# A change to a kernel

A Trainium2 kernel in raw Bass. Each change is traced through the code before it is run; then its result is given, and at the end why.

## The inputs

From the reference program:

~~~python
kernel_name = 'mk_gnn_ffn_d2_gnn_r8_2f459b'
~~~

The reference program's inputs, by name, type and shape:

~~~text
x: float32 [6250, 256]
src: int32 [200000]
dst: int32 [200000]
L0_gnn_W: float32 [256, 256]
L0_gnn_attn_l: float32 [4, 64]
L0_gnn_attn_r: float32 [4, 64]
L0_gnn_bias: float32 [256]
L0_ffn_gate_w: float32 [256, 8]
L0_ffn_gate_b: float32 [8]
L0_ffn_w1: float32 [8, 256, 1024]
L0_ffn_b1: float32 [8, 1024]
L0_ffn_w2: float32 [8, 1024, 256]
L0_ffn_b2: float32 [8, 256]
L1_gnn_W0: float32 [256, 256]
L1_gnn_b0: float32 [256]
L1_gnn_g0: float32 [256]
L1_gnn_bt0: float32 [256]
L1_gnn_W1: float32 [256, 256]
L1_gnn_b1: float32 [256]
L1_gnn_g1: float32 [256]
L1_gnn_bt1: float32 [256]
L1_ffn_Wr: float32 [256, 8]
L1_ffn_br: float32 [8]
L1_ffn_ln_g: float32 [8, 256]
L1_ffn_ln_b: float32 [8, 256]
L1_ffn_W1: float32 [8, 256, 1024]
L1_ffn_b1: float32 [8, 1024]
L1_ffn_W2: float32 [8, 1024, 256]
L1_ffn_b2: float32 [8, 256]
~~~

## The kernel

This version passes the check below. Parts that the changes do not touch are left out, as marked.

~~~python
import math
from contextlib import ExitStack
import numpy as np
import concourse.bass as bass
from concourse import mybir
F32 = mybir.dt.float32
I32 = mybir.dt.int32
BF16 = mybir.dt.bfloat16
F16 = mybir.dt.float16
F32R = mybir.dt.float32r
ALU = mybir.AluOpType
ACT = mybir.ActivationFunctionType
AX_X = mybir.AxisListType.X
RMAX = bass.bass_isa.ReduceOp.max
P = 128
D = 256
KC = D // P
N = 6250
NT = math.ceil(N / P)
LAST = N - (NT - 1) * P
TB = 7
# ... lines 22 to 24 left out
HEADS = 4
HD = D // HEADS
E = 200000
EB = 256
NB = math.ceil(E / EB)
NBP = NB + 2
UN = 16
GS = 8
# ... lines 33 to 42 stand in the diff
GW = D + HEADS
MW = GW + 1
# ... lines 45 to 59 left out
ARENA = 30720
VB = 2048
NVB = NBP * EB // VB
VT = math.ceil((N + (E - 1) // VB) / P)
# ... lines 64 to 69 left out
WG = math.ceil(NW / P)
UW = 4
UNITS = NW // UW
# ... lines 73 to 76 left out
BCOL = BK * P
OR = 16
PG = 4
LB = 8
KB = 2
AT = NT * P
# ... lines 83 to 88 left out
NC = NT // CT
CW = CT * P
assert NC * CT == NT and NC % 2 == 1
def wait(eng, sem, value):
    if isinstance(value, int) and value <= 0:
        return
    eng.wait_ge(sem, value)
def rolled(eng, count, body):
    body(0)
    with eng.Fori(1, count) as i:
        body(i)
class Chain:
    def __init__(self, eng, sem):
        self.eng, self.sem, self.n = eng, sem, 0
    def __call__(self, ins):
        self.n += 1
        ins.then_inc(self.sem, 1)
        self.eng.wait_ge(self.sem, self.n)
def build(nc, x, src, dst, g0_w, g0_al, g0_ar, g0_bias, f0_gw, f0_gb, f0_w1, f0_b1, f0_w2, f0_b2,
          g1_w0, g1_b0, g1_g0, g1_bt0, g1_w1, g1_b1, g1_g1, g1_bt1, f1_wr, f1_br, f1_lg, f1_lb,
          f1_w1, f1_b1, f1_w2, f1_b2, out):
    src_pad = nc.dram_tensor("src_pad", [NBP * EB], I32).ap()
# ... lines 111 to 116 stand in the diff
    edge_rows = nc.dram_tensor("edge_rows", [NKEPT * EB, AW], F32).ap()
    expert_flat = nc.dram_tensor("expert_in", [P * ZROW], F32).ap()
# ... lines 119 to 121 left out
    with ExitStack() as ctx:
        ctx.enter_context(nc.allow_non_contiguous_dma(reason="a few short index and bias loads"))
        def sb(name, shape, dt=F32):
            return ctx.enter_context(nc.sbuf_tensor(name, shape, dt))
        taken = []
        def sem(name):
            taken.append(nc.alloc_semaphore(name=name))
            return taken[-1]
# ... lines 130 to 133 left out
        psum_all = ctx.enter_context(nc.psum_tensor("banks", [P, 8 * 512], F32))
        psum = [psum_all[:, i * 512:(i + 1) * 512] for i in range(8)]
# ... lines 136 to 138 left out
        arena = sb("arena", [P, ARENA])
        used = [0]
        def room(width):
            used[0] += width
# ... lines 143 to 148 stand in the diff
        got = room(GS * 2 * AW).rearrange("p (u j n) -> p u j n", u=GS, j=2)
        msg = room(RB * 2 * AW).rearrange("p (u j n) -> p u j n", u=RB, j=2)
# ... lines 151 to 163 left out
        w2_sb = arena[:, 0:W2W].rearrange("p (e c d) -> p e c d", e=NE, c=FC)
        w1_ring = arena[:, W2W:W2W + 2 * KC * FF].rearrange("p (s c f) -> p s c f", s=2, c=KC)
# ... lines 166 to 172 stand in the diff
        wgcn_at = ARENA - KC * D
        lists_end = used[0]
# ... lines 175 to 180 left out
        iota_n = sb("iota_n", [P, P])
        rings = sb("rings", [P, TB * (D + AW)])
        y_ring = rings[:, 0:TB * D].rearrange("p (t d) -> p t d", t=TB)
# ... lines 184 to 190 stand in the diff
        y_out = rings[:, y_at:y_at + 2 * D].rearrange("p (s d) -> p s d", s=2)
        y_near = rings[:, y_at + 2 * D:y_at + 3 * D]
# ... lines 193 to 212 left out
        small = sb("small", [P, 64])
# ... lines 214 to 219 left out
        slot = sb("slot", [P, 4, NT], I32)
        number = sb("number", [P, NT])
# ... lines 222 to 228 stand in the diff
        ident16 = sb("ident16", [P, P], BF16)
        tri16 = sb("tri16", [P, P], BF16)
# ... lines 231 to 237 stand in the diff
            return a[:, bass.ds(v, 1)]
        k_c, k_x, k_pad, k_stats = sem("k_c"), sem("k_x"), sem("k_pad"), sem("k_stats")
        with nc.Block() as block:
# ... lines 241 to 267 left out
            def _(sp):
# ... lines 269 to 276 left out
                while done < rowsp:
                    n = min(P, rowsp - done)
                    lo = E + 4 * done
                    for to, c in ((src_pad, 0), (dst_pad, 4)):
                        sp.dma_start(to[lo:lo + 4 * n].rearrange("(a b) -> a b", b=4),
# ... lines 282 to 289 stand in the diff
            def tmp(width):
                at[0] += width
# ... lines 292 to 298 left out
            trow = both[0:1, 0:BCOL]
# ... lines 300 to 303 left out
            wnum, wlow, pstart = tmp(WG), tmp(WG), tmp(WG)
            pcol, wcol, ccol, lowcol, c4 = (tmp(BK) for _ in range(5))
# ... lines 306 to 312 stand in the diff
            tmp(GS * EB + GS * 2 * AW)
            msg_at = at[0]
# ... lines 315 to 319 left out
            ind = tmp(WG * BCOL // 2).bitcast(BF16).rearrange("p (g n) -> p g n", g=WG)
# ... lines 321 to 464 left out
                                                    ).then_inc(g_, 16)
                    pool.wait_ge(g_, 32 * BK)
# ... lines 467 to 472 stand in the diff
                    link(dve.tensor_tensor(by_pair(rel), by_pair(rel),
                                           lowcol.unsqueeze(2).broadcast_to([P, BK, CH]), ALU.subtract))
# ... lines 475 to 484 left out
                    mark["pairs"] = link.n
# ... lines 486 to 491 stand in the diff
                        dve.tensor_scalar((kcols16, bcols16)[a][:, k * P:(k + 1) * P], psum[n % 8][:, 0:P], 16384.0, None,
# ... lines 493 to 502 left out
                clear = sem("clear")
# ... lines 504 to 512 left out
                def fill_dve(dve):
                        dve.wait_ge(t_, 2 * BK)
                        for p in range(BP):
                            if p % LB == 0:
                                if p >= OR:
                                    dve.wait_ge(done, (p - OR + LB) // PG)
                                dve.tensor_tensor(oh_b[:, p // LB % (OR // LB), :, :], lanes16,
                                                  bcols16[:, p:p + LB].unsqueeze(1).broadcast_to([P, P, LB]), ALU.is_equal)
                            if p % KB == 0:
                                last = dve.tensor_tensor(oh_k[:, p // KB % (OR // KB), :, :], keys16,
                                                         kcols16[:, p:p + KB].unsqueeze(1).broadcast_to([P, KEYS, KB]),
                                                         ALU.is_equal)
                                if p % LB == LB - KB:
# ... lines 526 to 532 stand in the diff
                            if p % 16 == 0:
                                at_ = load_many(mybir.EngineType.PE, ptab, p, 16, 0, 7 * 512 + UNITS,
                                                "a bank masked to 7 << 9, in a leading step with a count of 1 to UNITS under it")
                            bank = at_[p % 16]
                            if p % PG == 0:
# ... lines 538 to 540 left out
                                if p % LB == 0:
                                    pe.wait_ge(hot, p // LB + 1)
# ... lines 543 to 550 left out
                def fill_act(act):
# ... lines 552 to 559 left out
                        for u in range(UNITS):
# ... lines 561 to 569 left out
                            if u + UR < UNITS:
                                act.wait_ge(copied, u + 1)
                                act.copy(unit(u), blank.unsqueeze(1).broadcast_to([P, UW, KEYS])).then_inc(zeroed, 1)
                            if j == 0 and t:
                                store(t - 1)
                        store(VT - 1)
# ... lines 576 to 600 stand in the diff
                    body(0)
# ... lines 602 to 611 stand in the diff
                            pool.indirect_dma_start(out=got[:, r, j, :], out_offset=None, in_=table0,
# ... lines 613 to 615 left out
                def fetch_edges(pool):
                        for n in range(NKEPT):
                            turn, r = divmod(n, GS)
                            i, k = divmod(n, len(KEPT))
                            wait(pool, s_st[r], 16 * turn)
# ... lines 621 to 628 left out
                def keep_sp(sp):
                        for n in range(NKEPT):
                            turn, r = divmod(n, GS)
                            sp.wait_ge(s_keep[r], 32 * (turn + 1))
                            sp.dma_start(edge_rows[n * EB:(n + 1) * EB, :].rearrange("(j p) d -> p j d", p=P),
                                         got[:, r, :, :]).then_inc(s_st[r], 16)
                        for r in range(GS):
                            sp.wait_ge(s_st[r], 16 * stores[r])
                def walk_sp(sp):
                        def load(i, u):
                            wait(sp, s_m, UN * i + u - GS + 1)
# ... lines 640 to 685 stand in the diff
                            wait(dve, s_den, UN * i + u - RB + 1)
                            dve.tensor_reduce(zsum, banks_e[u].rearrange("p j k h -> p j h k"), AX_X,
                                              ALU.add).then_inc(s_c, 1)
                        def score_left(i, u):
                            zsum = zt[:, u % RB, :, :]
                            dve.wait_ge(s_c, 2 * (UN * i + u) + 1)
                            if u in KEPT:
                                dve.wait_ge(s_ld[u], 16 * (i + 1))
                            else:
                                dve.wait_ge(s_g[u], 32 * (i + 1))
                            dve.tensor_tensor(zsum, zsum, got[:, u % GS, :, D:AW], ALU.add).then_inc(s_c, 1)
                        def score_max(i, u):
                            dve.wait_ge(s_c, 2 * (UN * i + u) + 2)
                            dve.tensor_tensor(zt[:, u % RB, :, 0:4], zt[:, u % RB, :, 0:4], zt[:, u % RB, :, 4:8],
# ... lines 700 to 788 stand in the diff
                    def _(dve):
# ... lines 790 to 813 left out
        cooked = acc_flat[:, 0:2 * PCH * EB].rearrange("p (a k e) -> p a k e", a=2, k=PCH)
# ... lines 815 to 820 left out
        trow = acc_flat[0:1, base + 8:base + 8 + PCOL]
        ind = acc_flat[:, base + 8 + PCOL:base + 8 + 2 * PCOL]
        trow2 = acc_flat[0:1, base + 8 + PCOL:base + 8 + PCOL + PAIRS + 4]
        b2 = base + 8 + 2 * PCOL
        pcol = acc_flat[:, b2:b2 + PCH]
        tcol = acc_flat[:, b2 + 8:b2 + 8 + PCH]
        bcol = acc_flat[:, b2 + 16:b2 + 16 + PCH]
# ... lines 828 to 834 stand in the diff
        zero_to = expert_flat[0:P * zspan].rearrange("(p c) -> p c", p=P)
        count_sp, count_rows, count_dve, count_pe, fetch_pairs, attend_and_count = count_plan()
        with nc.Block() as block:
            @block.sync
            def _(sp):
                sp.dma_start(last_i.rearrange("a (b c) -> a b c", c=1),
                             dst_pad.rearrange("(a b c) -> a b c", a=1, c=EB)[:, :, EB - 1:EB]).then_inc(q_in, 16)
# ... lines 842 to 844 left out
                sp.dma_start(xres[0:LAST, NT - 1, :], x[(NT - 1) * P:N, :]).then_inc(k_x, 16)
# ... lines 846 to 851 stand in the diff
                sp.wait_ge(k_x, 16 * ((NT - 1) // 8 + 1))
# ... lines 853 to 872 left out
            def _(dve):
# ... lines 874 to 887 left out
                dve.wait_ge(q_pe, 2)
                link(dve.tensor_copy(tcol, psum[2][:, 0:PCH]))
                link(dve.tensor_tensor(bcol, pcol, tcol, ALU.subtract))
                link(dve.tensor_scalar(bidx, bcol, float(NBP - 1), None, ALU.min))
                link(dve.tensor_scalar(lowcol, tcol, float(P), None, ALU.mult))
# ... lines 893 to 914 stand in the diff
                            n = (2 * k + a) * 2 + j
                            dve.wait_ge(q_pe, 3 + n)
                            dve.tensor_copy(to.rearrange("p (c j) -> p j c", j=2)[:, j, k * P:(k + 1) * P],
                                            psum[n % 8][:, 0:P]).then_inc(q_t, 1)
            @block.tensor
            def _(pe):
                pe.wait_ge(q_v, 1)
# ... lines 922 to 924 left out
                last.then_inc(q_pe, 1)
                pe.wait_ge(q_v, 6)
# ... lines 927 to 929 left out
                for h in range(2):
                    last = pe.matmul(psum[3 + h][0:1, 0:PCOL // 2], tile_one[0:NT, 0:1],
# ... lines 932 to 938 stand in the diff
                            n = (2 * k + a) * 2 + j
                            if n >= 8:
                                pe.wait_ge(q_t, n - 7)
                            pe.transpose(psum[n % 8][:, 0:P], cooked[:, a, k, j * P:(j + 1) * P],
                                         ident[:, :]).then_inc(q_pe, 1)
        def row_stats(tag, sync=None, landed=None, made=None):
            s_st, s_v, s_sq = sem(tag + "_st"), sem(tag + "_v"), sem(tag + "_sq")
# ... lines 946 to 975 left out
        def project(tag, width, w_sb, rows_of, evac, load, n_load, before=None, n_before=0, store=None, gather=None):
            s = {n: sem(tag + "_" + n) for n in ("w", "y", "t", "yt", "f", "e", "b", "q", "h", "n")}
# ... lines 978 to 1061 left out
                    def turn(i, u):
                        k = i * TB + u
                        pe.wait_ge(s["y"], k + 1)
                        wait(pe, s["yt"], k - 1)
                        for c in range(KC):
                            last = pe.transpose(psum[TURN[u]][:, c * P:(c + 1) * P],
                                                cols(y_ring[:, u, :], c), ident[:, :])
                        last.then_inc(s["t"], 1)
# ... lines 1070 to 1077 left out
                    def body(i):
                        for u in range(TB):
                            turn(i, u)
                            if u:
                                product(i, u - 1)
                            elif not (isinstance(i, int) and i == 0):
                                product(i - 1, TB - 1)
# ... lines 1085 to 1091 left out
                sem(tag + "_" + n) for n in ("bias", "pe", "v", "r", "c", "acc", "blank", "wiped",
                                             "k", "d", "s", "sq", "first", "mean", "clear"))
            wipe_to = expert_flat.rearrange("(p i j c) -> p i j c", p=P, i=VT // 2, j=4)
            s_a = [sem(f"{tag}_a{c}") for c in range(NC)]
            o_cv, o_used, o_h = (sem(tag + "_" + n) for n in ("cv", "used", "h"))
# ... lines 1097 to 1102 left out
            def steps(eng, body):
                body(0)
                body(1)
                with eng.Fori(2, half) as i:
                    body(i)
# ... lines 1108 to 1154 left out
                    def body(i):
                        for u in range(2):
                            tile(i, u)
# ... lines 1158 to 1161 left out
                    def widen(t, u, c):
                        act.wait_ge(s_a[c], 16 * t + 16)
                        wait(act, o_used, NC * t + c - 1)
                        w = (u + c) % 2
                        act.copy(a_wide[:, w * CW:(w + 1) * CW], a_ring[:, c, :]).then_inc(o_cv, 1)
# ... lines 1167 to 1174 left out
                    def body(i):
                        for u in range(2):
                            t = 2 * i + u
                            early = isinstance(t, int)
                            for c in range(NC):
                                widen(t, u, c)
                                if c == 1 and not (early and t < 1):
                                    upper_sum(t - 1, 1 - u)
                                if c == 5 and not (early and t < 2):
                                    squares_of(t - 2, u)
# ... lines 1185 to 1247 left out
        def own_peaks():
# ... lines 1249 to 1256 left out
            with nc.Block() as block:
# ... lines 1258 to 1273 left out
                def _(dve):
                    def pair(n, own_, t):
                        at = [1]
                        def link(ins):
                            ins.then_inc(f_v, 1)
                            at[0] += 1
                            dve.wait_ge(f_v, ops * n + at[0])
# ... lines 1281 to 1300 left out
                    with dve.If(is_wide(dve)):
# ... lines 1302 to 1304 left out
                        with dve.Fori(0, STEPS) as i:
                            for w in range(UN // 4):
                                word = dve.value_load(tpack[0:1, bass.ds(UN // 4 * i + w, 1)],
                                                      min_val=0, max_val=(1 << 24) - 1)
# ... lines 1309 to 1312 left out
                def _(pe):
                    with pe.If(is_wide(pe)):
                        with pe.Fori(0, PAIRS) as n:
                            pe.wait_ge(f_v, ops * n + 4 + 2 * HEADS)
                            for j in range(2):
# ... lines 1318 to 1324 stand in the diff
                sp.dma_start(attn[:, a, :], v.rearrange("h d -> (h d)").partition_broadcast(P)).then_inc(s, 16)
        def build_gat(dve, s):
# ... lines 1327 to 1482 left out
                sem(tag + "_" + n) for n in ("w", "w2", "keep", "y", "t", "yt", "f", "v", "a", "hit", "pre", "row",
                                             "slot", "bn", "var", "root", "ln"))
# ... lines 1485 to 1523 left out
                    def weights(e):
                        sp.dma_start(w2_sb[:, e, :, :], w2[e].rearrange("(c k) d -> k c d", c=FC)).then_inc(s_w2, 16)
# ... lines 1526 to 1593 left out
                    def turn(t):
                        g, u = divmod(t, TB)
                        pe.wait_ge(s_y, t + 1)
                        wait(pe, s_yt, t - 2)
                        for c in range(KC):
                            last = pe.transpose(cols(psum[t % 3], c), cols(gate_rows(g, u), c), ident[:, :])
                        last.then_inc(s_t, 1)
# ... lines 1601 to 1784 left out
                sem(tag + "_" + n) for n in ("w", "b", "bt", "t", "x", "h", "hm", "y", "yo", "go", "p", "c", "k"))
# ... lines 1786 to 1794 left out
            def steps(eng, body):
                body(0)
                with eng.Fori(1, half - 1) as i:
                    body(i)
                body(half - 1)
# ... lines 1800 to 1812 left out
                    def load(k, u):
                        r = sp.value_load(tile_r[0:1, bass.ds(k, 1)], min_val=0, max_val=NE * RT1)
                        wait(sp, s_p, k - 1)
                        sp.dma_start(x_in[:, u, :], expert_in[bass.ds(r * P, P), :]).then_inc(s_in[u], 16)
# ... lines 1817 to 1825 left out
                    def body(i):
                        for u in range(2):
                            k = 2 * i + u
                            if not (isinstance(k, int) and k + 2 >= tiles):
                                load(k + 2, u)
                                load_w1(k + 2, u)
# ... lines 1832 to 1877 left out
                        def link(ins):
                            ins.then_inc(s_c, 1)
                            at[0] += 1
                            dve.wait_ge(s_c, links * k + at[0])
# ... lines 1882 to 1907 left out
                    def body(i):
                        for u in range(2):
                            k = 2 * i + u
                            if not last_(k):
                                rows_in(k + 1, 1 - u)
                            if not first(k):
                                rows_out(k - 1, 1 - u)
                            if not last_(k):
                                keep(k + 1, 1 - u)
# ... lines 1917 to 1944 left out
                    def turn(k, u):
                        pe.wait_ge(s_in[u], 8 * (k - u) + 16)
                        wait(pe, s_x, k - 1)
                        for c in range(KC):
                            last = pe.transpose(cols(psum[4 + u], c), cols(x_in[:, u, :], c), ident[:, :])
                        last.then_inc(s_t, 1)
# ... lines 1951 to 1973 left out
                    def body(i):
                        for u in range(2):
                            k = 2 * i + u
                            e = None if first(k) else expert(k - 1)
                            layer1(k, u)
                            if not last_(k):
                                turn(k + 1, 1 - u)
                            if not first(k):
                                layer2(k - 1, 1 - u, e)
# ... lines 1983 to 1985 left out
            def load(sp, s):
                sp.dma_start(wgcn, w.rearrange("(c k) n -> k c n", c=KC)).then_inc(s, 16)
# ... lines 1988 to 2006 left out
            s_m, s_v, s_sq = (sem(tag + "_" + n) for n in ("m", "v", "sq"))
# ... lines 2008 to 2074 left out
~~~

## The check

Each version is built for the chip and then run in the instruction-level simulator with its race detector on. The run must end, and the outputs must be finite and agree with the reference within bounds. A version can fail by a data race, a semaphore race, a deadlock, NaN or inf, wrong values, a read of memory that it has not written, or a refusal by the build. The simulator fills memory that was never written with NaN and refuses most reads of bytes that still belong to an earlier tile.

## Change 1, to the kernel above

~~~diff
--- before.py
+++ after.py
@@ -33,10 +33,13 @@
 RB = 4
 PAIRS = math.ceil((NB + NT - 1) / UN) * UN
 STEPS = PAIRS // UN
+HALF = PAIRS // 2
+TR = 8
+NS = 4
 KEPT = (0, 2, 5, 7, 9, 12, 14)
 LIVE = tuple(u for u in range(UN) if u not in KEPT)
 NKEPT = len(KEPT) * STEPS
-assert UN % GS == 0 and GS % RB == 0
+assert UN % GS == 0 and GS % RB == 0 and UN % (2 * NS) == 0
 PCH = math.ceil(PAIRS / P)
 PCOL = PCH * P
 AW = 264
@@ -111,6 +114,7 @@
     dst_pad = nc.dram_tensor("dst_pad", [NBP * EB], I32).ap()
     src_cols = nc.dram_tensor("src_cols", [P, PCOL * 2], I32).ap()
     dst_cols = nc.dram_tensor("dst_cols", [P, PCOL * 2], F32).ap()
+    near_rows = nc.dram_tensor("near_rows", [PAIRS * EB], F16).ap()
     table0 = nc.dram_tensor("table0", [NT * P, AW], F32).ap()
     counts = nc.dram_tensor("counts", [VT * P, AT], F16).ap()
     x_kept = nc.dram_tensor("x_kept", [(NT + 1) * P, D], F32).ap()
@@ -143,6 +147,7 @@
             return arena[:, used[0] - width:used[0]]
         acc_flat = room(NT * AW)
         acc = acc_flat.rearrange("p (t d) -> p t d", t=NT)
+        acc_x = room(AW)
         src_sb = room(PCOL * 2).bitcast(I32)
         dst_sb = room(PCOL * 2)
         onehot = room(GS * EB).rearrange("p (u j n) -> p u j n", u=GS, j=2)
@@ -166,7 +171,7 @@
         b2_bc = arena[:, W2W + 2 * KC * FF:W2W + 2 * KC * FF + NE * D]
         send_at = W2W + 2 * KC * FF + NE * D
         assert send_at + 2 * 2 * TB * RW <= ARENA
-        zeros_at = NT * AW + 4 * PCOL + GS * EB + 2 * GS * AW + 2 * RB * AW + P
+        zeros_at = (NT + 1) * AW + 4 * PCOL + GS * EB + 2 * GS * AW + 2 * RB * AW + P
         parts = nc.alloc_sbuf_tensor_at("parts", [P, NT * 2 * D], F32R, offset=arena_at).ap()
         ring_at = NT * 2 * D
         a_ring = arena[:, ring_at:ring_at + AT // 2].bitcast(F16).rearrange("p (c n) -> p c n", c=NC)
@@ -184,7 +189,8 @@
         yt_ring = sb("yt_ring", [P, 3, D])
         stage_flat = rings[:, TB * D:]
         stage = stage_flat.rearrange("p (t d) -> p t d", t=TB)
-        onehot_t = stage_flat[:, 0:RB * P].bitcast(BF16).rearrange("p (u j n) -> p u j n", u=RB, j=2)
+        onehot_t = stage_flat[:, 0:TR * P].bitcast(BF16).rearrange("p (u e) -> p u e", u=TR)
+        near_bc = dst_sb[:, 0:NS * EB].bitcast(F16).rearrange("p (s u e) -> p s u e", s=NS, u=2)
         hmid = rings[:, 0:2 * FF].rearrange("p (s c n) -> p s c n", s=2, c=FC)
         x_in = rings[:, 2 * FF:2 * FF + 2 * RW].rearrange("p (s d) -> p s d", s=2)
         y_at = 2 * FF + 2 * RW
@@ -222,7 +228,8 @@
         aside = sb("aside", [P, 1])
         idx_ring = sb("idx_ring", [P, 2 * GS], I32)
         tpack = sb("tpack", [1, PAIRS // 4], I32)
-        tpack3 = sb("tpack3", [1, PAIRS // 4], I32)
+        tpack_acc = sb("tpack_acc", [1, PAIRS // 4], I32)
+        fresh = sb("fresh", [1, STEPS], I32)
         tile_e = sb("tile_e", [1, P], I32)
         tile_r = sb("tile_r", [1, P], I32)
         real_of = sb("real_of", [P, 2, VT])
@@ -231,7 +238,7 @@
         all16 = sb("all16", [P, P], BF16)
         wide = sb("wide", [1, 1], I32)
         def pair_of(i, u):
-            return UN * i + u
+            return UN // 2 * i + u // 2 + HALF * (u % 2)
         def cols(a, c):
             return a[:, c * P:(c + 1) * P]
         def own(a, v):
@@ -282,8 +289,8 @@
                                      idx_ring[0:n, c:c + 4]).then_inc(k_pad, 16)
                     done += n
                 sp.wait_ge(k_pad, 16 * (2 + 2 * math.ceil(rowsp / P)))
-        q_in, q_c, q_pe, q_g, q_t, q_o, q_v, q_z, q_zero = (sem(n) for n in
-            ("q_in", "q_c", "q_pe", "q_g", "q_t", "q_o", "q_v", "q_z", "q_zero"))
+        q_in, q_c, q_pe, q_g, q_t, q_o, q_v, q_z, q_zero, q_near, q_rows = (sem(n) for n in
+            ("q_in", "q_c", "q_pe", "q_g", "q_t", "q_o", "q_v", "q_z", "q_zero", "q_near", "q_rows"))
         HB = NBP // 2
         def count_plan():
             at = [0]
@@ -306,7 +313,7 @@
             cidx, c4_i = tmp(BK).bitcast(I32), tmp(BK).bitcast(I32)
             kiota = tmp(KEYS)
             assert at[0] <= NT * AW
-            at[0] = NT * AW + 4 * PCOL
+            at[0] = (NT + 1) * AW + 4 * PCOL
             onehot_at = at[0]
             onehot16 = onehot.rearrange("p u j n -> p (u j n)").bitcast(BF16).rearrange(
                 "p (u j n w) -> p u j n w", u=GS, j=2, w=2)
@@ -467,6 +474,26 @@
             def attend():
                 v_, pe_, t_ = (sem("cook_" + n) for n in ("v", "pe", "t"))
                 mark = {}
+                tag, gw, mw = "gat_walk", AW, MW
+                s_oh, s_t, s_b, s_z, s_w, s_den, s_m, s_a, s_acc, s_c, s_one, s_low, s_up, s_near, s_lanes = (
+                    sem(tag + "_" + n) for n in ("oh", "t", "b", "z", "w", "den", "m", "a", "acc", "c", "one", "low", "up",
+                                                 "near", "lanes"))
+                s_row = [sem(f"{tag}_row{r}") for r in range(NS)]
+                s_g = {u: sem(f"{tag}_g{u}") for u in LIVE}
+                s_ld = {u: sem(f"{tag}_ld{u}") for u in KEPT}
+                s_keep = [sem(f"{tag}_keep{r}") for r in range(GS)]
+                s_st = [sem(f"{tag}_st{r}") for r in range(GS)]
+                stores = [len(range(r, NKEPT, GS)) for r in range(GS)]
+                near16 = rings[:, 0:PCOL].bitcast(F16)
+                pair_lanes = rings[:, PCOL:PCOL + P].bitcast(F16).rearrange("p (n j) -> p n j", j=2)
+                hot16 = rings[:, PCOL + P:PCOL + P + RB * P].bitcast(BF16).rearrange("p (r n j) -> p r n j", r=RB, j=2)
+                assert PCOL + P + RB * P <= TB * D
+                zt = small[:, :].rearrange("p (u j h) -> p u j h", u=RB, j=2)
+                banks_e = [psum[2 + u % 2][:, 0:48].rearrange("p (j k h) -> p j k h", j=2, k=3) for u in range(UN)]
+                banks_a = [psum[4 + 2 * (u % 2)] for u in range(UN)]
+                mark_at = [(4 + u % 2) * 512 + 511 for u in range(UN)]
+                banks_w = [psum[u % 2][:, 0:2 * HEADS].rearrange("p (j h) -> p j h", j=2) for u in range(UN)]
+                assert mw < 512
                 def cook_dve(dve):
                     link = Chain(dve, v_)
                     link(dve.tensor_copy(rel, dst_i))
@@ -486,6 +513,7 @@
                     link(dve.memset(blank, 0.0))
                     link(dve.tensor_copy(keys16, kiota.unsqueeze(2).broadcast_to([P, KEYS, KB])))
                     mark["cooked"] = link.n
+                    dve.tensor_scalar(near16, dst_sb, 16384.0, None, ALU.min).then_inc(s_near, 1)
                     for n in range(2 * BK):
                         k, a = n // 2, n % 2
                         dve.wait_ge(pe_, 1 + n)
@@ -526,7 +554,7 @@
                                     last.then_inc(hot, 1)
                         dve.wait_ge(done, BP // PG)
                         dve.wait_ge(copied, UNITS)
-                        dve.memset(acc_flat[:, AT:], 0.0).then_inc(clear, 1)
+                        dve.memset(arena[:, AT:(NT + 1) * AW], 0.0).then_inc(clear, 1)
                 def fill_pe(pe):
                         pe.wait_ge(v_, mark["cooked"])
                         for p in range(BP):
@@ -576,25 +604,6 @@
                         for u in range(2):
                             act.wait_ge(stored[u], 16 * (VT // 2))
                         act.copy(acc_flat[:, 0:AT], blank[:, 0:1].broadcast_to([P, AT])).then_inc(clear, 1)
-                tag, gw, mw = "gat_walk", AW, MW
-                s_oh, s_t, s_ht, s_b, s_z, s_w, s_den, s_m, s_a, s_acc, s_c, s_one, s_low, s_up, s_near = (
-                    sem(tag + "_" + n) for n in ("oh", "t", "ht", "b", "z", "w", "den", "m", "a", "acc", "c", "one", "low", "up",
-                                                 "near"))
-                s_g = {u: sem(f"{tag}_g{u}") for u in LIVE}
-                s_ld = {u: sem(f"{tag}_ld{u}") for u in KEPT}
-                s_keep = [sem(f"{tag}_keep{r}") for r in range(GS)]
-                s_st = [sem(f"{tag}_st{r}") for r in range(GS)]
-                stores = [len(range(r, NKEPT, GS)) for r in range(GS)]
-                near16 = rings[:, 0:PCOL].bitcast(F16)
-                pair_lanes = rings[:, PCOL:PCOL + P].bitcast(F16).rearrange("p (n j) -> p n j", j=2)
-                hot16 = rings[:, PCOL + P:PCOL + P + RB * P].bitcast(BF16).rearrange("p (r n j) -> p r n j", r=RB, j=2)
-                assert PCOL + P + RB * P <= TB * D
-                zt = small[:, :].rearrange("p (u j h) -> p u j h", u=RB, j=2)
-                banks_t = [psum[u % 2][:, 0:EB] for u in range(UN)]
-                banks_e = [psum[2 + u % 2][:, 0:48].rearrange("p (j k h) -> p j k h", j=2, k=3) for u in range(UN)]
-                banks_a = [psum[4 + u % RB] for u in range(UN)]
-                banks_w = [psum[4 + u % RB][:, 512 - 2 * HEADS:512].rearrange("p (j h) -> p j h", j=2) for u in range(UN)]
-                assert mw + 2 * HEADS <= 512
                 def final(i):
                     return isinstance(i, int) and i == STEPS - 1
                 def steps(eng, body):
@@ -602,10 +611,10 @@
                     with eng.Fori(1, STEPS - 1) as i:
                         body(i)
                     body(STEPS - 1)
-                def tiles_of(eng, i, kind, table):
+                def tiles_of(eng, first, n, kind, table):
                     words = nc.values_load_multi_w_load_instructions(
-                        table[0:1, bass.ds(i * (UN // 4), UN // 4)], engines=(kind,), min_val=0, max_val=(1 << 24) - 1,
-                        skip_runtime_bounds_check_because="four tile numbers, each a count of at most NT - 1, in six bits each")[1]
+                        table[0:1, bass.ds(first, n)], engines=(kind,), min_val=0, max_val=(1 << 24) - 1,
+                        skip_runtime_bounds_check_because="four tile numbers, each a count of at most NT, in six bits each")[1]
                     return lambda u: eng.snap((words[u // 4] // (1 << (6 * (u % 4)))) % 64)
                 def fetch(pool, r, pair, landed):
                         for j in range(2):
@@ -640,46 +649,69 @@
                             row = (len(KEPT) * i + KEPT.index(u)) * EB
                             sp.dma_start(got[:, u % GS, :, :], edge_rows[bass.ds(row, EB), :].rearrange(
                                 "(j p) d -> p j d", p=P)).then_inc(s_ld[u], 16)
-                        rolled(sp, STEPS, lambda i: [load(i, u) for u in KEPT])
+                        def load_row(i, v):
+                            wait(sp, s_t, UN * i + 2 * (v - NS) + 2)
+                            at_ = (UN // 2 * i + v) * 2 * EB
+                            sp.dma_start(near_bc[:, v % NS, :, :].rearrange("p u e -> p (u e)"),
+                                         near_rows[bass.ds(at_, 2 * EB)].partition_broadcast(P)).then_inc(s_row[v % NS], 16)
+                        sp.wait_ge(s_near, 1)
+                        for v in range(2):
+                            load_row(0, v)
+                        def body(i):
+                            for u in range(UN):
+                                if u % 2 == 0 and (u + 4 < UN or not final(i)):
+                                    v = u // 2 + 2
+                                    load_row(i + v // (UN // 2), v % (UN // 2))
+                                if u in KEPT:
+                                    load(i, u)
+                        steps(sp, body)
                 def walk_act(act):
-                        def copy_onehot(i, u):
-                            act.wait_ge(s_t, UN * i + u + 1)
-                            act.copy(onehot_t[:, u % RB, :, :].rearrange("p j n -> p (j n)"), banks_t[u]).then_inc(s_ht, 1)
                         def widen(i, u):
                             n = UN * i + u
                             act.wait_ge(s_oh, n + 1)
                             wait(act, s_a, n - GS + 1)
                             act.copy(onehot[:, u % GS, :, :], hot16[:, u % RB, :, :].rearrange("p n j -> p j n")).then_inc(s_up, 1)
                         def weights(i, u):
+                            n = UN * i + u
                             z = zt[:, u % RB, :, 0:4]
-                            act.wait_ge(s_z, UN * i + u + 1)
+                            act.wait_ge(s_z, n + 1)
                             act.activation(z, z, ACT.Relu, scale=-1.0).then_inc(s_low, 1)
-                            act.wait_ge(s_low, UN * i + u + 1)
-                            wait(act, s_acc, UN * i + u - RB + 1)
+                            act.wait_ge(s_low, n + 1)
+                            wait(act, s_m, n - 1)
                             act.activation(banks_w[u], z, ACT.Exp, scale=-1.0).then_inc(s_w, 1)
+                            wait(act, s_a, n - RB + 1)
                             act.activation(msg[:, u % RB, :, D:GW], z, ACT.Exp, scale=-1.0).then_inc(s_den, 1)
-                        for u in range(3):
+                        def collect(i, u, t):
+                            n = UN * i + u
+                            act.wait_ge(s_a, n + 1)
+                            wait(act, s_acc, n)
+                            act.copy(arena[:, bass.ds(t * AW, mw)], banks_a[u][:, 0:mw]).then_inc(s_acc, 1)
+                        for u in range(RB):
                             widen(0, u)
-                            copy_onehot(0, u)
-                        widen(0, 3)
-                        weights(0, 0)
+                        for u in range(2):
+                            weights(0, u)
+                        act.wait_ge(clear, 2)
                         def body(i):
+                            tile = tiles_of(act, i * (UN // 4), UN // 4, mybir.EngineType.Activation, tpack_acc)
                             for u in range(UN):
-                                if u + 1 < UN or not final(i):
-                                    weights(i + (u + 1) // UN, (u + 1) % UN)
-                                if u + 3 < UN or not final(i):
-                                    copy_onehot(i + (u + 3) // UN, (u + 3) % UN)
+                                if u + 2 < UN or not final(i):
+                                    weights(i + (u + 2) // UN, (u + 2) % UN)
                                 if u + RB < UN or not final(i):
                                     widen(i + (u + RB) // UN, (u + RB) % UN)
+                                collect(i, u, tile(u))
                         steps(act, body)
                 def walk_dve(dve):
                         def make_onehot(i, u):
-                            n = UN * i + u
-                            wait(dve, s_t, n - RB + 1)
-                            wait(dve, s_up, n - RB + 1)
+                            wait(dve, s_up, UN * i + u - RB + 1)
                             dve.tensor_tensor(hot16[:, u % RB, :, :], pair_lanes,
                                               near16[:, bass.ds(2 * pair_of(i, u), 2)].unsqueeze(1).broadcast_to([P, P, 2]),
                                               ALU.is_equal).then_inc(s_oh, 1)
+                        def make_turned(i, u):
+                            v = u // 2
+                            dve.wait_ge(s_row[v % NS], 16 * (UN // 2 // NS * i + v // NS + 1))
+                            wait(dve, s_b, UN * i + u - TR + 1)
+                            dve.tensor_scalar(onehot_t[:, u % TR, :], near_bc[:, v % NS, u % 2, :], number[:, 0:1], None,
+                                              ALU.is_equal).then_inc(s_t, 1)
                         def score_sum(i, u):
                             zsum = zt[:, u % RB, :, :]
                             dve.wait_ge(s_b, UN * i + u + 1)
@@ -700,89 +732,78 @@
                                               ALU.max).then_inc(s_z, 1)
                         def messages(i, u):
                             dve.wait_ge(s_w, UN * i + u + 1)
+                            wait(dve, s_a, UN * i + u - RB + 1)
                             dve.tensor_tensor(
                                 msg[:, u % RB, :, 0:D].rearrange("p j (h d) -> p j h d", h=HEADS),
                                 got[:, u % GS, :, 0:D].rearrange("p j (h d) -> p j h d", h=HEADS),
                                 banks_w[u].unsqueeze(3).broadcast_to([P, 2, HEADS, HD]),
                                 ALU.mult).then_inc(s_m, 1)
-                        def collect(i, u, t):
-                            n = UN * i + u
-                            dve.wait_ge(s_a, n + 1)
-                            wait(dve, s_acc, n)
-                            cell = arena[:, bass.ds(t * AW, mw)]
-                            dve.tensor_tensor(cell, cell, banks_a[u][:, 0:mw], ALU.add).then_inc(s_acc, 1)
                         dve.memset(msg[:, :, :, GW:AW], 1.0).then_inc(s_one, 1)
-                        dve.tensor_scalar(near16, dst_sb, 16384.0, None, ALU.min).then_inc(s_near, 1)
-                        dve.tensor_copy(pair_lanes, iota_n[:, :].unsqueeze(2).broadcast_to([P, P, 2])).then_inc(s_near, 1)
-                        dve.wait_ge(s_near, 2)
-                        for u in range(RB + 1):
-                            make_onehot(0, u)
-                        for u in range(2):
+                        dve.tensor_copy(pair_lanes, iota_n[:, :].unsqueeze(2).broadcast_to([P, P, 2])).then_inc(s_lanes, 1)
+                        dve.wait_ge(s_lanes, 1)
+                        for u in range(TR - 2):
+                            make_turned(0, u)
+                            if u < RB + 1:
+                                make_onehot(0, u)
+                        for u in range(3):
                             score_sum(0, u)
                             score_left(0, u)
                             score_max(0, u)
                         messages(0, 0)
-                        dve.wait_ge(clear, 2)
                         def body(i):
-                            tile = tiles_of(dve, i, mybir.EngineType.DVE, tpack)
                             for u in range(UN):
-                                two = (u + 2 < UN or not final(i)) and (i + (u + 2) // UN, (u + 2) % UN)
-                                one = (u + 1 < UN or not final(i)) and (i + (u + 1) // UN, (u + 1) % UN)
-                                if two:
-                                    score_sum(*two)
-                                if one:
-                                    messages(*one)
-                                if two:
-                                    score_left(*two)
+                                ahead = (u + 3 < UN or not final(i)) and (i + (u + 3) // UN, (u + 3) % UN)
+                                if ahead:
+                                    score_sum(*ahead)
+                                if u + 1 < UN or not final(i):
+                                    messages(i + (u + 1) // UN, (u + 1) % UN)
+                                if ahead:
+                                    score_left(*ahead)
                                 if u + RB + 1 < UN or not final(i):
                                     make_onehot(i + (u + RB + 1) // UN, (u + RB + 1) % UN)
-                                if two:
-                                    score_max(*two)
-                                collect(i, u, tile(u))
+                                if ahead:
+                                    score_max(*ahead)
+                                if u + TR - 2 < UN or not final(i):
+                                    make_turned(i + (u + TR - 2) // UN, (u + TR - 2) % UN)
                         steps(dve, body)
+                        dve.wait_ge(s_acc, PAIRS)
+                        shared = dve.value_load(tpack[0:1, PAIRS // 4 - 1:PAIRS // 4], min_val=0, max_val=(1 << 24) - 1)
+                        cell = arena[:, bass.ds(dve.snap((shared // (1 << 12)) % 64) * AW, mw)]
+                        dve.tensor_tensor(cell, cell, acc_x[:, 0:mw], ALU.add)
                 def walk_pe(pe):
-                        def turn(i, u):
-                            pe.wait_ge(s_oh, UN * i + u + 1)
-                            wait(pe, s_ht, UN * i + u - 1)
-                            for j in range(2):
-                                last = pe.matmul(banks_t[u][:, j * P:(j + 1) * P], hot16[:, u % RB, :, j], ident16[:, :],
-                                                 start=True, stop=True)
-                            last.then_inc(s_t, 1)
                         def spread(i, u, t):
-                            pe.wait_ge(s_ht, UN * i + u + 1)
+                            pe.wait_ge(s_t, UN * i + u + 1)
                             wait(pe, s_z, UN * i + u - 1)
                             for j in range(2):
                                 last = pe.matmul(banks_e[u][:, j, :, :].rearrange("p k h -> p (k h)"),
-                                                 onehot_t[:, u % RB, j, :],
+                                                 onehot_t[:, u % TR, j * P:(j + 1) * P],
                                                  arena16[:, bass.ds(t * 24 + parts_at, 24)], start=True, stop=True)
                             last.then_inc(s_b, 1)
-                        def add_up(i, u):
+                        def add_up(i, u, other):
                             n = UN * i + u
                             pe.wait_ge(s_m, n + 1)
                             pe.wait_ge(s_den, n + 1)
                             pe.wait_ge(s_up, n + 1)
-                            wait(pe, s_acc, n - RB + 1)
+                            wait(pe, s_acc, n - 1)
+                            pe.matmul(psum_all[:, bass.ds(other * 512 + mark_at[u], 1)], ident16[:, :], ident16[:, 0:1],
+                                      start=True, stop=True, skip_group_check=True)
                             for j in range(2):
                                 last = pe.matmul(banks_a[u][:, 0:mw], onehot[:, u % GS, j, :], msg[:, u % RB, j, 0:mw],
-                                                 start=(j == 0), stop=(j == 1))
+                                                 start=False, stop=False, skip_group_check=True)
                             last.then_inc(s_a, 1)
                         pe.wait_ge(copied, UNITS)
                         pe.wait_ge(s_one, 1)
                         early = pe.value_load(tpack[0:1, 0:1], min_val=0, max_val=(1 << 24) - 1)
-                        for u in range(2):
-                            turn(0, u)
-                        for u in range(3):
+                        for u in range(4):
                             spread(0, u, pe.snap((early // (1 << (6 * u))) % 64))
-                            if u < 2:
-                                turn(0, u + 2)
                         def body(i):
-                            tile = tiles_of(pe, i, mybir.EngineType.PE, tpack3)
+                            some = UN // 4 - (1 if final(i) else 0)
+                            tile = tiles_of(pe, i * (UN // 4) + 1, some, mybir.EngineType.PE, tpack)
+                            flags = pe.value_load(fresh[0:1, bass.ds(i, 1)], min_val=0, max_val=(1 << UN) - 1)
                             for u in range(UN):
-                                add_up(i, u)
+                                add_up(i, u, pe.snap((flags // (1 << u)) % 2))
                                 if u + 4 < UN or not final(i):
-                                    turn(i + (u + 4) // UN, (u + 4) % UN)
-                                if u + 3 < UN or not final(i):
-                                    spread(i + (u + 3) // UN, (u + 3) % UN, tile(u))
+                                    spread(i + (u + 4) // UN, (u + 4) % UN, tile(u))
                         steps(pe, body)
                 with nc.Block() as block:
                     @block.vector
@@ -828,7 +849,12 @@
         bidx = acc_flat[:, b2 + 24:b2 + 24 + PCH].bitcast(I32)
         lowcol = acc_flat[:, b2 + 32:b2 + 32 + PCH]
         packed = acc_flat[0:1, b2 + 64:b2 + 64 + PAIRS // 4]
-        assert b2 + 64 + PAIRS // 4 <= AT
+        same = acc_flat[0:1, b2 + 64 + PAIRS // 4:b2 + 64 + PAIRS // 4 + PAIRS]
+        assert b2 + 64 + PAIRS // 4 + PAIRS <= AT + P * LB // 2
+        near_st = ind.bitcast(F16).rearrange("p (k e) -> p k e", k=PCH)
+        listed = {}
+        edges = sorted({*range(0, PAIRS, P), HALF, PAIRS})
+        row_cuts = [(lo, hi, lo // P, lo // HALF) for lo, hi in zip(edges, edges[1:])]
         zeros = arena[:, zeros_at:zeros_at + TB * D]
         zspan = (NE * RT0 + 1) * RW
         zcuts = [(lo, min(TB * D, zspan - lo)) for lo in range(0, zspan, TB * D)]
@@ -846,6 +872,12 @@
                 sp.wait_ge(q_z, 1)
                 for lo, n in zcuts:
                     sp.dma_start(zero_to[:, lo:lo + n], zeros[:, 0:n]).then_inc(q_zero, 16)
+                walked = near_rows.rearrange("(q s e) -> s q e", s=2, e=EB)
+                for lo, hi, k, stream in row_cuts:
+                    sp.wait_ge(q_near, k + 1)
+                    first = lo - stream * HALF
+                    sp.dma_start(walked[stream, first:first + hi - lo, :],
+                                 near_st[lo - k * P:hi - k * P, k, :]).then_inc(q_rows, 16)
                 sp.wait_ge(q_t, 4 * PCH)
                 sp.dma_start(src_cols, src_sb).then_inc(q_o, 16)
                 sp.dma_start(dst_cols, dst_sb).then_inc(q_o, 16)
@@ -893,22 +925,47 @@
                 for h in range(2):
                     link(dve.tensor_copy(trow[:, h * (PCOL // 2):(h + 1) * (PCOL // 2)],
                                          psum[3 + h][0:1, 0:PCOL // 2]))
-                link(dve.memset(trow2[:, PAIRS:PAIRS + 4], 0.0))
-                link(dve.tensor_copy(trow2[:, 0:PAIRS], trow[:, 0:PAIRS]))
-                for table, lo in ((tpack, 0), (tpack3, 3)):
-                    four = trow2[:, lo:lo + PAIRS].rearrange("p (s u) -> p u s", u=4)
+                by_stream = trow2[:, 0:PAIRS].rearrange("p (q s) -> p s q", s=2)
+                four = trow2[:, 0:PAIRS].rearrange("p (s u) -> p u s", u=4)
+                def pack(table):
                     link(dve.scalar_tensor_tensor(out=packed, in0=four[:, 3, :], scalar=64.0, in1=four[:, 2, :],
                                                   op0=ALU.mult, op1=ALU.add))
                     link(dve.scalar_tensor_tensor(out=packed, in0=packed, scalar=64.0, in1=four[:, 1, :],
                                                   op0=ALU.mult, op1=ALU.add))
                     link(dve.scalar_tensor_tensor(out=table[0:1, :], in0=packed, scalar=64.0, in1=four[:, 0, :],
                                                   op0=ALU.mult, op1=ALU.add))
+                for k in range(2):
+                    link(dve.tensor_copy(by_stream[:, k, :], trow[:, k * HALF:(k + 1) * HALF]))
+                pack(tpack)
+                own_ = trow[:, HALF:PAIRS]
+                link(dve.tensor_scalar(same[:, 0:HALF], own_, trow[:, HALF - 1:HALF], None, ALU.is_equal))
+                link(dve.scalar_tensor_tensor(out=same[:, 0:HALF], in0=own_, scalar=-float(NT), in1=same[:, 0:HALF],
+                                              op0=ALU.add, op1=ALU.mult))
+                link(dve.tensor_tensor(by_stream[:, 1, :], own_, same[:, 0:HALF], ALU.subtract))
+                pack(tpack_acc)
+                link(dve.tensor_tensor(same[:, 1:PAIRS], trow[:, 1:PAIRS], trow[:, 0:PAIRS - 1], ALU.is_equal))
+                link(dve.memset(same[:, 0:1], 0.0))
+                link(dve.memset(same[:, HALF:HALF + 1], 0.0))
+                link(dve.scalar_tensor_tensor(out=trow2[:, 0:HALF], in0=same[:, HALF:PAIRS], scalar=-2.0, in1=same[:, 0:HALF],
+                                              op0=ALU.mult, op1=ALU.add))
+                half, wide_, now, then = HALF, 4.0, trow2, same
+                while half > STEPS:
+                    pair = now[:, 0:half].rearrange("p (n k) -> p k n", k=2)
+                    half //= 2
+                    link(dve.scalar_tensor_tensor(out=then[:, 0:half], in0=pair[:, 1, :], scalar=wide_, in1=pair[:, 0, :],
+                                                  op0=ALU.mult, op1=ALU.add))
+                    wide_, now, then = wide_ * wide_, then, now
+                assert half == STEPS
+                link(dve.tensor_scalar(fresh[0:1, :], now[:, 0:STEPS], float(2 * (4 ** (UN // 2) - 1) // 3), None, ALU.add))
+                listed["q_v"] = link.n
                 count_dve(dve)
                 dve.wait_ge(q_g, 16 * 2 * PCH)
                 for k in range(PCH):
                     dve.tensor_copy(cooked[:, 0, k, :], raw[:, 0, k, :]).then_inc(q_v, 1)
                     dve.tensor_scalar(cooked[:, 1, k, :], raw[:, 1, k, :], lowcol[:, k:k + 1], None,
                                       ALU.subtract).then_inc(q_v, 1)
+                    dve.wait_ge(q_v, listed["q_v"] + 2 * k + 2)
+                    dve.tensor_scalar(near_st[:, k, :], cooked[:, 1, k, :], 16384.0, 1.0, ALU.min, ALU.add).then_inc(q_near, 1)
                 for k in range(PCH):
                     for a, to in enumerate((src_sb, dst_sb)):
                         for j in range(2):
@@ -932,7 +989,7 @@
                                      ind[0:NT, h * (PCOL // 2):(h + 1) * (PCOL // 2)], start=True, stop=True)
                 last.then_inc(q_pe, 1)
                 count_pe(pe)
-                pe.wait_ge(q_v, 15 + 1 + 4 + 2 * PCH)
+                pe.wait_ge(q_v, listed["q_v"] + 2 * PCH)
                 for k in range(PCH):
                     for a in range(2):
                         for j in range(2):
@@ -1318,7 +1375,8 @@
                                 for h in range(HEADS):
                                     last = pe.transpose(cols(psum[j], h), masked[:, j, h, :], ident[:, :])
                             last.then_inc(f_t, 1)
-        row_stats("ln0", lambda sp: (sp.wait_ge(q_zero, 16 * len(zcuts)), sp.wait_ge(q_o, 32)), None, k_stats)
+        row_stats("ln0", lambda sp: (sp.wait_ge(q_zero, 16 * len(zcuts)), sp.wait_ge(q_o, 32),
+                                      sp.wait_ge(q_rows, 16 * len(row_cuts))), None, k_stats)
         def load_gat(sp, s):
             sp.dma_start(wraw, g0_w.rearrange("(c k) n -> k c n", c=KC)).then_inc(s, 16)
             for a, v in enumerate((g0_al, g0_ar)):
~~~

### Trace

1. Hunks in order.
   - Constants HALF, TR, NS and an assert. DRAM `near_rows`. Arena room `acc_x`; `zeros_at` moved by AW.
   - `onehot_t` now has 8 slots of [P,256]; `near_bc` is laid over `dst_sb`. `tpack3` gives way to `tpack_acc` and `fresh`.
   - `pair_of` makes two streams. Semaphores `q_near`, `q_rows`; the count plan's offset moves.
   - `attend`: `s_ht` goes, `s_lanes` and `s_row` come; `banks_a` uses banks 4/6, `banks_w` banks 0/1, a mark column in banks 4..6. `near16` moves into `cook_dve`; the clear covers `acc_x`.
   - Walk: SP loads rows, ACT collects, DVE builds the turned one-hot, PE accumulates across pairs.
   - First block: `same`, `near_st`, DMAs to `near_rows`, new packed tables, `listed`; the ln0 sync waits for `q_rows`.

2. Sizes. NT=49, NB=782, PAIRS=832, STEPS=52, HALF=416, PCH=7, PCOL=896. `near_bc` takes 1024 of `dst_sb`'s 1792 columns. `onehot_t` takes 1024 of 1848. `acc_x` is 12936..13200, and `memset(arena[:, AT:(NT+1)*AW], 0.0)` ends at 13200, where `src_sb` starts. `zeros_at` and the count offset both use (NT+1)*AW. The layouts agree.

3. Row order. Walk number n=16i+u is pair 8i+u//2+416(u%2), so q=n//2 and stream n%2. `walked` places pair (s,q) at (2q+s)*EB; `load_row` reads (8i+v)*512, 512 long, which is both streams of q=8i+v. Cuts are 0,128,256,384,416,512,640,768,832: the piece at 416 takes k=3, partitions 32..128, stream 1, first 0; the piece at 512 takes first=96. These match.

4. Does the `q_v` count still hold? The old constant was 15+1+4=20. Printed links from `tcol` on are 4, then 2, 2 and 6, making 14; with the 6 that PE waits for, 20. So `link.n` is the right base, and +2k+2 covers both `cooked` writes. SP waits for `q_near` before `q_t`; DVE raises `q_near` in its earlier loop. No cycle.

5. `near_st` lies over `ind`, and `trow2` lies in its row 0. PE's read of `ind` ended at `q_pe` 2; DVE's reads of `trow2` are chained. The `q_rows` wait keeps the bytes through the DMA. `same` reaches past AT and is bounded by P*LB//2; whichever tile stands there is in lines left out, though the count's DVE work follows the chained reads.

6. `fresh`: first `trow2`=s0-2*s1, folded with weights 4, 16, 256 from 416 to 208, 104, 52. Adding 2*(4^8-1)/3 gives s0+2(1-s1) per pair of bits. Even u: bit 1 means same tile, so the mark goes to bank 5; bit 0 puts it in bank 4, u's own. Odd u: bit 1 puts it in bank 6, its own; bit 0 in bank 5. `same` is zero at 0 and HALF, so both streams start fresh. Values stay at most 65535.

7. Does start=False add correctly? The Trainium skill's PSUM page states that `first_mm` clears the bits of the whole bank in the written quadrants. The mark at column 511 covers 128 partitions, so on a fresh tile j=0 overwrites columns 0..260 and j=1 adds. On a repeated tile the bits remain and both add. `act.copy` in `collect` therefore stores a running sum, and the last store per tile is complete.

8. A tile spanning the streams: stream 1's equal tile is replaced, own-(own-NT)=NT, so it goes to `acc_x`. The ending reads word 207, field 2, n=830, pair 415, the last pair of stream 0, and adds `acc_x` there after `s_acc` reaches 832. Six bits hold 49. Closed.

9. Rings. `make_turned(n)` waits `s_b`>=n-7, which is spread(n-8). Row V waits `s_t`>=2V-6, which covers both readers of V-4; its arrival count is 16*(V//4+1). At V=4 the wait is 2, at V=415 it is 824. `add_up(n)` waits `s_acc`>=n-1, so collect(n-2) has left that bank. `weights(n)` waits `s_m`>=n-1 before the two-bank `banks_w`, and `s_a`>=n-3 before `msg`. `messages` adds that `s_a` wait too. ACT, DVE and PE touch different banks when they overlap.

10. Can `near16` be read before it lands, since DVE no longer waits on `s_near`? Its write precedes `pair_lanes` on the same engine, and DVE waits `s_lanes` 1. The skill calls the VectorE queue strict FIFO; the passing `oh_b`, covered only by a later instruction's `hot`, shows the detector takes this order. `near_bc` may overwrite `dst_sb` only after SP's `wait_ge(s_near, 1)`.

11. Cycle test at DVE step n. score_sum(n+3) needs spread(n+3), at PE step n-1 behind add_up(n-1). That needs messages(n-1), weights(n-1), widen(n-1) and collect(n-3). ACT reaches weights(n-1) at step n-3 and needs messages(n-3) and add_up(n-5); widen(n+1) there needs `s_oh` n+2, and n+5 exist. collect(n-3) needs add_up(n-3). All are earlier. make_turned(n+6) needs V=n/2+3, issued at SP position n+2, behind loads needing at most messages(n-7). The prelude's six turned slots need V 0..2; V=2 comes at SP position 0 without a wait. Last body: PE loads three words and u+4<16 uses only those; SP stops at V=415; DVE's guards stop at n=831.

12. Edge matching: `near_st` holds min(...)+1 and is compared with `number[:, 0:1]`. Whether `number` starts at 1 is set in lines left out; the added 1.0 is consistent only with p+1. F16 holds 1..128 exactly, and rounded large or negative values cannot match. Edge e splits into j*128+p exactly as `near16` and `got` do.

13. Legality: `messages` takes one PSUM input and one SBUF input; ACT writes F32 to PSUM; the mark and the `arena` cell use register offsets as the passing fill and collect did. Register and semaphore growth is small, and its limits are not printed.

14. No fault follows from the printed lines. The riskiest access is continued accumulation in banks 4 and 6, closed by `wait(pe, s_acc, n - 1)` and the mark in a third bank. Remaining doubt lies in `number` and the unseen overlays. The forecast is that the version passes.

Verdict before the run: it passes the check (chance of passing: 77 in 100).

### Result

The version passed the check. It also gave the right result on a Trainium2 chip.

## Why change 1 passed

A near version failed with a data race:

~~~text
PsumBankConflict: PSUM bank conflict (core 0): Activation WRITE(banks) and the earlier DVE READ(banks) both use PSUM bank 0, partitions 0-31, and nothing orders them: the earlier instruction is DVE instruction #1998 and engine Activation is only synchronized with DVE instructions through #1997.
Prior Instruction I-5796 : DVE TensorTensor wait:S[gat_walk_w]>=1 out=[dt.float32@arena_set+23056:[[30720, 128], [264, 2], [1, 256]]] in=[dt.float32@arena_set+18832:[[30720, 128], [264, 2], [1, 256]], dt.float32@banks_set:[[4096, 128], [1, 8], [0, 64]]] op=AluOpType.mult  update:S[gat_walk_m]++1
[cut]
~~~

From that version to this one:

~~~diff
--- before.py
+++ after.py
@@ -678,4 +678,5 @@
                             act.activation(z, z, ACT.Relu, scale=-1.0).then_inc(s_low, 1)
                             act.wait_ge(s_low, n + 1)
+                            wait(act, s_m, n - 1)
                             act.activation(banks_w[u], z, ACT.Exp, scale=-1.0).then_inc(s_w, 1)
                             wait(act, s_a, n - RB + 1)
~~~

The place where the near version broke is `banks_w`. The change moves it from `psum[4 + u % RB]`, four banks, to `psum[u % 2]`, two banks. Pairs n and n-2 now share a bank, so the exponentials of pair n must not be written until `messages` of pair n-2 has read its own from that bank. Before the change, `wait(act, s_acc, UN * i + u - RB + 1)` protected the four-bank ring. Now `wait(act, s_m, n - 1)` does: for n=2 it demands `s_m` 1, raised by `messages(0, 0)`.

The near version lacks only that line. Its message names the DVE reader: a multiply waiting on `gat_walk_w` 1 and raising `gat_walk_m`, so pair 0's `messages`, instruction #1998. The Activation writer is given without a pair; likely it is `weights(0, 2)`. That call waits for `s_z` 3, raised by `score_max(0, 2)`, which DVE issues directly before `messages(0, 0)`. This fits "only synchronized with DVE instructions through #1997". The following `s_a` wait stands after the bank write and cannot help.

The rule that two engines on one bank and quadrant need an order comes from both the message and the Trainium skill's PSUM page, which describes `PSUM_COLLISION` on the chip. The near version on a chip: not run.

The trace in hindsight. The forecast was right. Step 9 decided it: "`weights(n)` waits `s_m`>=n-1 before the two-bank `banks_w`". Recounted, n=2 needs 1, n=3 needs 2, which are `messages` 0 and 1. Step 14 ranked accumulation in banks 4 and 6 as riskiest; the near run shows a failure at `banks_w`, which step 9 had closed.

Steps 5 and 12 rested on left-out lines: the tile past AT under `same`, and the start of `number`. The pass, in the simulator and on the chip, settles both as harmless for this test. Step 4's base of 6 links rested on PE's printed wait.

To carry over. When a change shrinks a PSUM ring or moves it to other banks, take each writer of slot n and check for a wait, placed before that write, on the last reader of the pair that held the slot; an earlier wait on the same engine may stop one instruction short of it.
